# Gram matmuls moved to a float32r hi/lo split, with the low halves stored inside a re-laid-out activation buffer

A Trainium2 kernel in raw Bass, reviewed for correctness before it was run.

## The reference

~~~python
import numpy as np
import jax
import jax.numpy as jnp
def _softmax(x, axis=-1):
    return jax.nn.softmax(x, axis=axis)
def _gelu(x):
    return jax.nn.gelu(x, approximate=True)
def _silu(x):
    return jax.nn.silu(x)
def _sigmoid(x):
    return jax.nn.sigmoid(x)
def _layernorm(x, axis=-1, eps=1e-05):
    m = jnp.mean(x, axis=axis, keepdims=True)
    v = jnp.var(x, axis=axis, keepdims=True)
    return (x - m) / jnp.sqrt(v + eps)
def _scatter_add(tgt, idx, src, axis=0):
    return tgt.at[idx].add(src)
def _segment_sum(src, seg, n):
    return jax.ops.segment_sum(src, seg, n)
kernel_name = 'mk_rec_standalone_d1_rec_r8_511c1a'
def setup_inputs(seed: int=0):
    np.random.seed(seed)
    _w = jnp.asarray
    def _rec_inputs():
        import jax
        import jax.numpy as jnp
        _rk = jax.random.key(seed)
        r_x_dense = -0.00338568 + 1.0005 * jax.random.normal(jax.random.fold_in(_rk, 1), (512, 13), jnp.float32)
        r_x_sparse = jnp.stack([jax.random.randint(jax.random.fold_in(jax.random.fold_in(_rk, 2), 0), (512,), 6, 49999, jnp.int32), jax.random.randint(jax.random.fold_in(jax.random.fold_in(_rk, 2), 1), (512,), 4, 49989, jnp.int32), jax.random.randint(jax.random.fold_in(jax.random.fold_in(_rk, 2), 2), (512,), 0, 49999, jnp.int32), jax.random.randint(jax.random.fold_in(jax.random.fold_in(_rk, 2), 3), (512,), 0, 49991, jnp.int32), jax.random.randint(jax.random.fold_in(jax.random.fold_in(_rk, 2), 4), (512,), 1, 49996, jnp.int32), jax.random.randint(jax.random.fold_in(jax.random.fold_in(_rk, 2), 5), (512,), 1, 6250, jnp.int32), jax.random.randint(jax.random.fold_in(jax.random.fold_in(_rk, 2), 6), (512,), 0, 49994, jnp.int32), jax.random.randint(jax.random.fold_in(jax.random.fold_in(_rk, 2), 7), (512,), 6, 49999, jnp.int32), jax.random.randint(jax.random.fold_in(jax.random.fold_in(_rk, 2), 8), (512,), 0, 6250, jnp.int32), jax.random.randint(jax.random.fold_in(jax.random.fold_in(_rk, 2), 9), (512,), 5, 49999, jnp.int32), jax.random.randint(jax.random.fold_in(jax.random.fold_in(_rk, 2), 10), (512,), 2, 49994, jnp.int32), jax.random.randint(jax.random.fold_in(jax.random.fold_in(_rk, 2), 11), (512,), 5, 49997, jnp.int32), jax.random.randint(jax.random.fold_in(jax.random.fold_in(_rk, 2), 12), (512,), 0, 49999, jnp.int32), jax.random.randint(jax.random.fold_in(jax.random.fold_in(_rk, 2), 13), (512,), 1, 49998, jnp.int32), jax.random.randint(jax.random.fold_in(jax.random.fold_in(_rk, 2), 14), (512,), 1, 49994, jnp.int32), jax.random.randint(jax.random.fold_in(jax.random.fold_in(_rk, 2), 15), (512,), 2, 6250, jnp.int32), jax.random.randint(jax.random.fold_in(jax.random.fold_in(_rk, 2), 16), (512,), 4, 49999, jnp.int32), jax.random.randint(jax.random.fold_in(jax.random.fold_in(_rk, 2), 17), (512,), 0, 6250, jnp.int32), jax.random.randint(jax.random.fold_in(jax.random.fold_in(_rk, 2), 18), (512,), 1, 49998, jnp.int32), jax.random.randint(jax.random.fold_in(jax.random.fold_in(_rk, 2), 19), (512,), 1, 49998, jnp.int32), jax.random.randint(jax.random.fold_in(jax.random.fold_in(_rk, 2), 20), (512,), 2, 49998, jnp.int32), jax.random.randint(jax.random.fold_in(jax.random.fold_in(_rk, 2), 21), (512,), 2, 49995, jnp.int32), jax.random.randint(jax.random.fold_in(jax.random.fold_in(_rk, 2), 22), (512,), 3, 49998, jnp.int32), jax.random.randint(jax.random.fold_in(jax.random.fold_in(_rk, 2), 23), (512,), 2, 49997, jnp.int32), jax.random.randint(jax.random.fold_in(jax.random.fold_in(_rk, 2), 24), (512,), 9, 6250, jnp.int32), jax.random.randint(jax.random.fold_in(jax.random.fold_in(_rk, 2), 25), (512,), 2, 49993, jnp.int32)], axis=1)
        return (r_x_dense, r_x_sparse)
    r_x_dense, r_x_sparse = _rec_inputs()
    def _L0_rec_setup():
        import jax, jax.numpy as jnp
        import numpy as np
        N_DENSE = 13
        N_FIELDS = 26
        VOCAB = 6250
        K = 64
        BATCH = 2048
        HID = N_FIELDS * (N_FIELDS - 1) // 2 + N_FIELDS * K + N_DENSE
        key = jax.random.key(seed)
        ks = jax.random.split(key, 7)
        x_dense = jax.random.normal(ks[0], (BATCH, N_DENSE), dtype=jnp.float32)
        x_sparse = jax.random.randint(ks[1], (BATCH, N_FIELDS), 0, VOCAB)
        lim_e = np.sqrt(6.0 / (VOCAB + K))
        emb_tables = jax.random.uniform(ks[2], (N_FIELDS, VOCAB, K), minval=-lim_e, maxval=lim_e, dtype=jnp.float32)
        lim1 = np.sqrt(1.0 / HID)
        w1 = jax.random.uniform(ks[3], (HID, HID), minval=-lim1, maxval=lim1, dtype=jnp.float32)
        b1 = jax.random.uniform(ks[4], (HID,), minval=-lim1, maxval=lim1, dtype=jnp.float32)
        w2 = jax.random.uniform(ks[5], (HID, 1), minval=-lim1, maxval=lim1, dtype=jnp.float32)
        b2 = jax.random.uniform(ks[6], (1,), minval=-lim1, maxval=lim1, dtype=jnp.float32)
        return {'x_dense': x_dense, 'x_sparse': x_sparse, 'emb_tables': emb_tables, 'w1': w1, 'b1': b1, 'w2': w2, 'b2': b2}
    _L0_rec_all = _L0_rec_setup()
    _L0_rec_in = {k: v for k, v in _L0_rec_all.items() if k in ('emb_tables', 'w1', 'b1', 'w2', 'b2')}
    del _L0_rec_all
    return {'r_x_dense': r_x_dense, 'r_x_sparse': r_x_sparse, 'L0_rec_emb_tables': _L0_rec_in['emb_tables'], 'L0_rec_w1': _L0_rec_in['w1'], 'L0_rec_b1': _L0_rec_in['b1'], 'L0_rec_w2': _L0_rec_in['w2'], 'L0_rec_b2': _L0_rec_in['b2']}
def reference(r_x_dense, r_x_sparse, L0_rec_emb_tables, L0_rec_w1, L0_rec_b1, L0_rec_w2, L0_rec_b2):
    import jax
    import jax.numpy as jnp
    def _L0_rec_ref(x_dense, x_sparse, emb_tables, w1, b1, w2, b2):
        import jax, jax.numpy as jnp
        import numpy as np
        N_DENSE = 13
        N_FIELDS = 26
        VOCAB = 6250
        K = 64
        BATCH = 2048
        HID = N_FIELDS * (N_FIELDS - 1) // 2 + N_FIELDS * K + N_DENSE
        B = x_dense.shape[0]
        field_idx = jnp.arange(N_FIELDS)
        sparse_embed = emb_tables[field_idx[None, :], x_sparse]
        z = sparse_embed.reshape(B, N_FIELDS * K)
        gram = jnp.einsum('bik,bjk->bij', sparse_embed, sparse_embed)
        iu, ju = jnp.triu_indices(N_FIELDS, k=1)
        inner = gram[:, iu, ju]
        dnn_in = jnp.concatenate([x_dense, z, inner], axis=-1)
        h = jax.nn.relu(dnn_in @ w1 + b1)
        out = jax.nn.sigmoid(h @ w2 + b2)
        return out
    y = _L0_rec_ref(r_x_dense, r_x_sparse, L0_rec_emb_tables, L0_rec_w1, L0_rec_b1, L0_rec_w2, L0_rec_b2)
    return y
_drawn_inputs = setup_inputs
def setup_inputs(seed=0):
    import zlib
    import numpy as np
    out = dict(_drawn_inputs(seed))
    spreads = {}
    factors = {'r_x_dense': 5.492,
     'L0_rec_emb_tables': 8.0,
     'L0_rec_w1': 6.258,
     'L0_rec_b1': 8.0,
     'L0_rec_w2': 7.857}
    for name, (base, spread) in spreads.items():
        noise = np.random.default_rng([zlib.crc32(name.encode()), seed]).standard_normal(out[name].shape)
        drawn = base * np.exp(spread * noise) if base else spread * noise
        out[name] = jnp.asarray(drawn.astype(out[name].dtype))
    for name, factor in factors.items():
        out[name] = (out[name] * factor).astype(out[name].dtype)
    return out
~~~

## The kernel before

This version passed the check below.

~~~python
from contextlib import ExitStack
import concourse.bass as bass
from concourse import mybir
ALU = mybir.AluOpType
ACT = mybir.ActivationFunctionType
AX = mybir.AxisListType
F32 = mybir.dt.float32
F32R = mybir.dt.float32r
I32 = mybir.dt.int32
U32 = mybir.dt.uint32
P = 128
BATCH, DENSE, FIELDS, VOCAB, K = 512, 13, 26, 6250, 64
PAIRS = FIELDS * (FIELDS - 1) // 2
HID = DENSE + FIELDS * K + PAIRS
BT = BATCH // P
ZT = FIELDS // 2
ROWS_G = FIELDS * FIELDS
HALF = FIELDS // 2
BLOCK_A = [9, 9, 7]
INNER = [n * HALF for n in BLOCK_A]
IT = len(BLOCK_A)
NT = ZT + IT
INNER_AT = [0, 0, DENSE]
ONES_AT = DENSE + INNER[-1]
KROWS = [P] * ZT + INNER[:-1] + [ONES_AT + 1]
CHUNKS = [[(0, 502), (502, 500)], [(1002, 500), (1502, 500)]]
HALF_AT = [0, 1002]
HALF_W = [1002, 1000]
HW = max(HALF_W)
RAW = 5
HL = 5
GROUPS = P // 4
PER_BANK = 4
ROUNDS = GROUPS // PER_BANK
AUX = 6
LEAD = 3
WARM = 20
FETCH = 14
PIECES = ([(0, t, h) for t in range(ZT) for h in (0, 1)]
          + [(0, t, h) for h in (1, 0) for t in range(ZT, NT)]
          + [(1, t, 1) for t in range(NT)] + [(2, t, 0) for t in range(NT)])
PIECE = {key: n for n, key in enumerate(PIECES)}
CELLS = {(0, 0): {0: 0, 1: 4}, (0, 1): {0: 2},
         (1, 1): {1: 0, 2: 2, 3: 4},
         (2, 0): {2: 0, 3: 2}}
RINGED = [n for n, (ph, t, h) in enumerate(PIECES) if t < ZT]
def products(ph, t):
    return [("product", PIECE[ph, t, h], bt) for h in ((0, 1) if ph == 0 else (2 - ph,)) for bt in CELLS[ph, h]]
def inner_products(ph, h, bt):
    return [("product", PIECE[ph, t, h], bt) for t in range(ZT, NT)]
def mixed(a, b):
    out = []
    for n in range(max(len(a), len(b))):
        out += a[n:n + 1] + b[n:n + 1]
    return out
def make_steps():
    def gram(bt):
        return [("gram", bt, rnd) for rnd in range(ROUNDS)]
    todo = [("transpose", 0, 0)]
    for t in range(ZT - 1):
        p = products(0, t)
        todo += p[:-1] + [("transpose", 0, t + 1)] + p[-1:]
    p = products(0, ZT - 1)
    todo += gram(0) + [("bounce", 0)] + gram(1) + [("bounce", 1), ("constants",)] + p[:2] + [("inner", 0)] + p[2:]
    todo += inner_products(0, 1, 0)
    todo += mixed(inner_products(0, 0, 0), [("transpose", 1, 0), ("inner", 1)])
    todo += mixed(inner_products(0, 0, 1), [("transpose", 1, t) for t in (1, 2, 3)])
    for t in range(ZT - 4):
        p = products(1, t)
        todo += p[:-1] + [("transpose", 1, t + 4)] + p[-1:]
    p = [s for t in range(ZT - 4, ZT) for s in products(1, t)]
    for bt in (2, 3):
        g = gram(bt)
        for n in range(0, ROUNDS, 2):
            todo += [p.pop(0)] + g[n:n + 2]
        todo += [("bounce", bt)]
    todo += p[:4] + [("inner", 2)] + p[4:]
    todo += inner_products(1, 1, 1) + inner_products(1, 1, 2) + [("inner", 3)] + inner_products(1, 1, 3)
    todo += [s for t in range(NT) for s in products(2, t)]
    steps, begun, split, loaded = [], 1 - LEAD, 0, 0
    left = [len(CELLS[ph, h]) for ph, t, h in PIECES]
    bounced = 0
    for step in todo:
        if step[0] == "product":
            begun = max(begun, step[1])
        while True:
            if (split < min(begun + LEAD, len(PIECES) - 1) + 1 and (split < HL or left[split - HL] == 0)
                    and (bounced >= 2 or split not in INNER_FIRST)
                    and (split not in RINGED or RINGED.index(split) < loaded)):
                steps.append(("split", split))
                split += 1
            elif (loaded < len(RINGED) and RINGED[loaded] <= begun + FETCH
                  and (loaded < RAW or RINGED[loaded - RAW] < split)):
                steps.append(("load", loaded))
                loaded += 1
            else:
                break
        steps.append(step)
        if step[0] == "product":
            left[step[1]] -= 1
        bounced += step[0] == "bounce"
    return steps
INNER_FIRST = [n for n, (ph, t, h) in enumerate(PIECES) if ph == 0 and t >= ZT]
STEPS = make_steps()
PRODUCTS = [s[1:] for s in STEPS if s[0] == "product"]
TRANSPOSES = [s[1:] for s in STEPS if s[0] == "transpose"]
SPLITS = [s for s in STEPS if s[0] in ("transpose", "inner")]
GRAMS = [s[1:] for s in STEPS if s[0] == "gram"]
AUX_USES = [[s for s in STEPS if s[0] in ("transpose", "gram") and s[2] % 2 == b] for b in range(2)]
COMPLETE = {}
for _k, (_n, _bt) in enumerate(PRODUCTS):
    if PIECES[_n][1] == NT - 1:
        COMPLETE[_k] = (PIECES[_n][0], CELLS[PIECES[_n][0], PIECES[_n][2]][_bt])
DRAINS = list(COMPLETE.values())
def split_count(bt, t):
    return SPLITS.index(("transpose", bt // 2, t) if t < ZT else ("inner", bt)) + 1
def transposed_count(pair, t):
    return TRANSPOSES.index((pair, t)) + 1
def gram_count(bt, rnd):
    return GRAMS.index((bt, rnd)) + 1
def products_through(n):
    return max(k for k, p in enumerate(PRODUCTS) if p[0] == n) + 1
def build(nc, x_dense, x_sparse, emb, w1, b1, w2, b2, w_rows, out, gram_dram):
    with ExitStack() as ctx:
        def sb(name, shape, dt):
            return ctx.enter_context(nc.sbuf_tensor(name, shape, dt))
        def sem(name):
            return ctx.enter_context(nc.semaphore(name))
        x_idx = sb("x_idx", [P, BT, FIELDS], I32)
        field_base = sb("field_base", [P, BT, FIELDS], I32)
        wrap = sb("wrap", [P, BT, FIELDS], F32)
        wrapped = sb("wrapped", [P, BT, FIELDS], F32)
        clamped = sb("clamped", [P, BT, FIELDS], F32)
        row_idx = sb("row_idx", [P, BT, FIELDS], U32)
        w_row_idx = sb("w_row_idx", [P, IT], U32)
        dense = sb("dense", [P, BT, DENSE], F32)
        ones = sb("ones", [P, P], F32)
        ident = sb("ident", [P, P], F32)
        E = sb("E", [P, ZT, 2, 2, K], F32)
        ET = sb("ET", [P, GROUPS, 4, 32], F32)
        G = sb("G", [P, FIELDS, P], F32)
        x_in = sb("x_in", [P, BT, IT, P], F32)
        x_hi = sb("x_hi", [P, NT, BATCH], F32R)
        x_lo = sb("x_lo", [P, NT, BATCH], F32R)
        w_raw = sb("w_raw", [P, RAW, HW], F32)
        w_in = sb("w_in", [P, IT, HID], F32)
        w_hi = sb("w_hi", [P, HL, HW], F32R)
        w_lo = sb("w_lo", [P, HL, HW], F32R)
        w2_all = sb("w2_all", [P, HID], F32)
        b2_all = sb("b2_all", [P, 1], F32)
        parts = sb("parts", [P, BT, 4], F32)
        logit = sb("logit", [P, BT], F32)
        result = sb("result", [P, BT], F32)
        bank = [ctx.enter_context(nc.psum_tensor(f"bank{n}", [P, 512], F32)) for n in range(8)]
        idx_landed = sem("idx_landed")
        base_ready = sem("base_ready")
        idx_step = sem("idx_step")
        idx_ready = sem("idx_ready")
        w_row_idx_landed = sem("w_row_idx_landed")
        bias_landed = sem("bias_landed")
        consts_landed = sem("consts_landed")
        dense_landed = sem("dense_landed")
        ones_ready = sem("ones_ready")
        ident_ready = sem("ident_ready")
        et_pad_ready = sem("et_pad_ready")
        ones_row_ready = sem("ones_row_ready")
        w_in_landed = sem("w_in_landed")
        e_landed = [sem(f"e_landed{t}") for t in range(ZT)]
        w_landed = [sem(f"w_landed{n}") for n in range(RAW)]
        dense_transposed = sem("dense_transposed")
        dense_copied = sem("dense_copied")
        e_transposed = sem("e_transposed")
        et0_ready = sem("et0_ready")
        et1_ready = sem("et1_ready")
        x_hi_ready = sem("x_hi_ready")
        x_split = sem("x_split")
        w_hi_ready = sem("w_hi_ready")
        w_split = sem("w_split")
        products_done = sem("products_done")
        drained = sem("drained")
        gram_done = sem("gram_done")
        g_copied_act = sem("g_copied_act")
        g_copied_dve = sem("g_copied_dve")
        g_stored = sem("g_stored")
        x_in_landed = [sem(f"x_in_landed{bt}") for bt in range(BT)]
        logit_ready = sem("logit_ready")
        result_ready = sem("result_ready")
        out_stored = sem("out_stored")
        emb_rows = emb.rearrange("f v k -> (f v) k")
        z_rows = w1[DENSE:DENSE + FIELDS * K, :].rearrange("(t p) n -> t p n", p=P)
        def w_source(n):
            ph, t, h = PIECES[n]
            if t < ZT:
                return w_raw[0:P, RINGED.index(n) % RAW, 0:HALF_W[h]]
            return w_in[0:KROWS[t], t - ZT, HALF_AT[h]:HALF_AT[h] + HALF_W[h]]
        def w_parts(n):
            ph, t, h = PIECES[n]
            return (w_hi[0:KROWS[t], n % HL, 0:HALF_W[h]], w_lo[0:KROWS[t], n % HL, 0:HALF_W[h]])
        def x_parts(pair, t):
            b = slice(2 * pair * P, (2 * pair + 2) * P)
            return x_hi[:, t, b], x_lo[:, t, b]
        INNER_PARTS = [(KROWS[ZT], slice(0, IT - 1)), (KROWS[NT - 1], slice(IT - 1, IT))]
        def x_inner_parts(bt, rows, tiles):
            b = slice(bt * P, (bt + 1) * P)
            return [x[0:rows, ZT + tiles.start:ZT + tiles.stop, b] for x in (x_hi, x_lo)]
        def et_view(src, r, f):
            return src[64 * f:64 * f + 64, r * P:(r + 1) * P].rearrange("k (s g) -> k s g", s=4)
        def et_place(r, t, f):
            return ET[64 * r:64 * r + 64, :, :, 2 * t + f].rearrange("k g s -> k s g")
        def gram_view(src, s):
            v = src[32 * s:32 * s + FIELDS, 0:PER_BANK * 4 * FIELDS]
            return v.rearrange("i (g s j) -> i g s j", g=PER_BANK, s=4)[:, :, s, :]
        def gram_place(r, s, rnd):
            v = G[32 * r:32 * r + FIELDS, :, 32 * s + PER_BANK * rnd:32 * s + PER_BANK * (rnd + 1)]
            return v.rearrange("i j g -> i g j")
        block = ctx.enter_context(nc.Block())
        @block.sync
        def _(sp):
            sp.dma_start(x_idx[:], x_sparse.rearrange("(p t) f -> p t f", t=BT)).then_inc(idx_landed, 16)
            for step in STEPS:
                if step[0] == "load":
                    m = step[1]
                    ph, t, h = PIECES[RINGED[m]]
                    if m == 4:
                        sp.wait_ge(e_landed[0], 64)
                    if m >= RAW:
                        sp.wait_ge(w_split, RINGED[m - RAW] + 1)
                    sp.dma_start(w_source(RINGED[m]), z_rows[t, :, HALF_AT[h]:HALF_AT[h] + HALF_W[h]])\
                      .then_inc(w_landed[m % RAW], 16)
                    if m == RAW - 1:
                        sp.dma_start(w_in[ONES_AT:ONES_AT + 1, IT - 1, :], b1.rearrange("(a n) -> a n", a=1))\
                          .then_inc(bias_landed, 16)
                if step[0] == "constants":
                    sp.dma_start(w2_all[:], w2.rearrange("n o -> (o n)").partition_broadcast(P))\
                      .then_inc(consts_landed, 16)
                    sp.dma_start(b2_all[:], b2.partition_broadcast(P)).then_inc(consts_landed, 16)
                if step[0] == "bounce":
                    bt = step[1]
                    r = bt % 2
                    sp.wait_ge(g_copied_act, gram_count(bt, ROUNDS - 1))
                    sp.wait_ge(g_copied_dve, gram_count(bt, ROUNDS - 1))
                    sp.dma_start(gram_dram[bt].rearrange("(i j) b -> i j b", i=FIELDS), G[32 * r:32 * r + FIELDS])\
                      .then_inc(g_stored, 16)
                    sp.wait_ge(g_stored, 16 * (bt + 1))
                    if bt == 0:
                        sp.wait_ge(ones_row_ready, 1)
                    a0 = 0
                    for m, n in enumerate(BLOCK_A):
                        flat = gram_dram[bt, (FIELDS + 1) * a0:(FIELDS + 1) * (a0 + n), :]
                        sp.dma_start(x_in[INNER_AT[m]:INNER_AT[m] + INNER[m], bt, m, :],
                                     flat.rearrange("(a d) b -> a d b", a=n)[:, 1:1 + HALF, :])\
                          .then_inc(x_in_landed[bt], 16)
                        a0 += n
            sp.wait_ge(result_ready, 1)
            sp.dma_start(out.rearrange("(p t) o -> p (t o)", t=BT), result[:]).then_inc(out_stored, 16)
            sp.wait_ge(out_stored, 16)
        @block.gpsimd
        def _(pool):
            nc.gpsimd.iota(field_base[:], [[0, BT], [VOCAB, FIELDS]], base=0, channel_multiplier=0)\
              .then_inc(base_ready, 1)
            nc.gpsimd.memset(ones[:], 1.0).then_inc(ones_ready, 1)
            nc.gpsimd.memset(ET[:, :, :, FIELDS:32], 0.0).then_inc(et_pad_ready, 1)
            pool.wait_ge(ones_ready, 1)
            nc.gpsimd.affine_select(out=ident[:], in_=ones[:], compare_op=ALU.is_equal, fill=0.0, base=0,
                                    pattern=[[-1, P]], channel_multiplier=1).then_inc(ident_ready, 1)
            pool.wait_ge(idx_ready, 1)
            for pair in range(2):
                for t in range(ZT):
                    if pair == 1:
                        pool.wait_ge(e_transposed, transposed_count(0, t))
                    for r in range(2):
                        for f in range(2):
                            at = row_idx[:, 2 * pair + r, 2 * t + f:2 * t + f + 1]
                            nc.gpsimd.indirect_dma_start(
                                out=E[:, t, r, f, :], out_offset=None, in_=emb_rows,
                                in_offset=bass.IndirectOffsetOnAxis(ap=at, axis=0)).then_inc(e_landed[t], 16)
                if pair == 0:
                    pool.wait_ge(w_row_idx_landed, 16)
                    for m in range(IT):
                        n = INNER_AT[m] + INNER[m]
                        nc.gpsimd.indirect_dma_start(
                            out=w_in[0:n, m, :], out_offset=None, in_=w1,
                            in_offset=bass.IndirectOffsetOnAxis(ap=w_row_idx[0:n, m:m + 1], axis=0))\
                          .then_inc(w_in_landed, 16)
        @block.scalar
        def _(act):
            act.dma_start(dense[:], x_dense.rearrange("(p t) d -> p t d", t=BT))\
               .then_inc(dense_landed, 16)
            act.dma_start(w_row_idx[:], w_rows).then_inc(w_row_idx_landed, 16)
            act.wait_ge(dense_transposed, 1)
            nc.scalar.copy(x_in[0:DENSE, :, IT - 1, :],
                           bank[AUX][0:DENSE, :].rearrange("p (a b) -> p a b", a=BT)).then_inc(dense_copied, 1)
            for step in STEPS:
                if step[0] == "split":
                    n = step[1]
                    if PIECES[n][1] < ZT:
                        m = RINGED.index(n)
                        act.wait_ge(w_landed[m % RAW], 16 * (m // RAW + 1))
                    else:
                        act.wait_ge(w_in_landed, 16 * IT)
                        act.wait_ge(bias_landed, 16)
                    if n >= HL:
                        act.wait_ge(products_done, products_through(n - HL))
                    nc.scalar.copy(w_parts(n)[0], w_source(n)).then_inc(w_hi_ready, 1)
                if step[0] == "transpose":
                    pair, t = step[1:]
                    src = bank[AUX + t % 2]
                    act.wait_ge(e_transposed, transposed_count(pair, t))
                    nc.scalar.copy(x_parts(pair, t)[0], src[:, 0:2 * P]).then_inc(x_hi_ready, 1)
                    if pair == 1:
                        act.wait_ge(gram_done, gram_count(1, ROUNDS - 1))
                    for r in ((0,), (0, 1))[pair]:
                        for f in range(2):
                            last = nc.scalar.copy(et_place(r, t, f), et_view(src, r, f))
                    last.then_inc(et0_ready, 1)
                if step[0] == "gram":
                    bt, rnd = step[1:]
                    act.wait_ge(gram_done, gram_count(bt, rnd))
                    if bt >= 2:
                        act.wait_ge(g_stored, 16 * (bt - 1))
                    for s in (0, 1):
                        last = nc.scalar.copy(gram_place(bt % 2, s, rnd), gram_view(bank[AUX + rnd % 2], s))
                    last.then_inc(g_copied_act, 1)
                if step[0] == "inner":
                    bt = step[1]
                    act.wait_ge(x_in_landed[bt], 16 * IT)
                    if bt == 0:
                        act.wait_ge(dense_copied, 1)
                        act.wait_ge(ones_row_ready, 1)
                    for rows, tiles in INNER_PARTS:
                        last = nc.scalar.copy(x_inner_parts(bt, rows, tiles)[0], x_in[0:rows, bt, tiles, :])
                    last.then_inc(x_hi_ready, 1)
            act.wait_ge(logit_ready, 1)
            act.wait_ge(consts_landed, 32)
            nc.scalar.activation(result[:], logit[:], ACT.Sigmoid, bias=b2_all[:, 0:1]).then_inc(result_ready, 1)
        @block.vector
        def _(dve):
            dve.wait_ge(idx_landed, 16)
            nc.vector.tensor_scalar(wrap[:], x_idx[:], 0.0, float(VOCAB), ALU.is_lt, ALU.mult).then_inc(idx_step, 1)
            dve.wait_ge(idx_step, 1)
            nc.vector.tensor_tensor(wrapped[:], x_idx[:], wrap[:], ALU.add).then_inc(idx_step, 1)
            dve.wait_ge(idx_step, 2)
            nc.vector.tensor_scalar(clamped[:], wrapped[:], 0.0, float(VOCAB - 1), ALU.max, ALU.min)\
              .then_inc(idx_step, 1)
            dve.wait_ge(idx_step, 3)
            dve.wait_ge(base_ready, 1)
            nc.vector.tensor_tensor(row_idx[:], clamped[:], field_base[:], ALU.add).then_inc(idx_ready, 1)
            nc.vector.memset(x_in[96:ONES_AT + 1, :, IT - 1, :], 1.0).then_inc(ones_row_ready, 1)
            for step in STEPS:
                if step[0] == "split":
                    n = step[1]
                    dve.wait_ge(w_hi_ready, n + 1)
                    hi, lo = w_parts(n)
                    nc.vector.tensor_tensor(lo, w_source(n), hi.bitcast(F32), ALU.subtract).then_inc(w_split, 1)
                if step[0] == "transpose":
                    pair, t = step[1:]
                    dve.wait_ge(x_hi_ready, SPLITS.index(step) + 1)
                    dve.wait_ge(et0_ready, transposed_count(pair, t))
                    hi, lo = x_parts(pair, t)
                    nc.vector.tensor_tensor(lo, bank[AUX + t % 2][:, 0:2 * P], hi.bitcast(F32), ALU.subtract)\
                      .then_inc(x_split, 1)
                    if pair == 0:
                        for f in range(2):
                            last = nc.vector.tensor_copy(et_place(1, t, f), et_view(bank[AUX + t % 2], 1, f))
                        last.then_inc(et1_ready, 1)
                if step[0] == "gram":
                    bt, rnd = step[1:]
                    dve.wait_ge(gram_done, gram_count(bt, rnd))
                    if bt >= 2:
                        dve.wait_ge(g_stored, 16 * (bt - 1))
                    for s in (2, 3):
                        last = nc.vector.tensor_copy(gram_place(bt % 2, s, rnd), gram_view(bank[AUX + rnd % 2], s))
                    last.then_inc(g_copied_dve, 1)
                if step[0] == "inner":
                    bt = step[1]
                    dve.wait_ge(x_hi_ready, SPLITS.index(step) + 1)
                    for rows, tiles in INNER_PARTS:
                        hi, lo = x_inner_parts(bt, rows, tiles)
                        last = nc.vector.tensor_tensor(lo, x_in[0:rows, bt, tiles, :], hi.bitcast(F32), ALU.subtract)
                    last.then_inc(x_split, 1)
                if step[0] == "product" and PIECES[step[1]][1] == NT - 1:
                    n, bt = step[1:]
                    ph, t, h = PIECES[n]
                    if (ph, CELLS[ph, h][bt]) == DRAINS[0]:
                        dve.wait_ge(consts_landed, 32)
                    dve.wait_ge(products_done, PRODUCTS.index((n, bt)) + 1)
                    for q, (at, width) in enumerate(CHUNKS[h]):
                        cell = bank[CELLS[ph, h][bt] + q][:, 0:width]
                        nc.vector.scalar_tensor_tensor(
                            out=cell, in0=cell, scalar=0.0, in1=w2_all[:, at:at + width], op0=ALU.max,
                            op1=ALU.mult, accum_out=parts[:, bt, 2 * h + q:2 * h + q + 1]).then_inc(drained, 1)
            dve.wait_ge(drained, 2 * len(DRAINS))
            nc.vector.tensor_reduce(logit[:], parts[:], AX.X, ALU.add).then_inc(logit_ready, 1)
        @block.tensor
        def _(pe):
            pe.wait_ge(ident_ready, 1)
            pe.wait_ge(dense_landed, 16)
            for bt in range(BT):
                last = nc.tensor.transpose(bank[AUX][0:DENSE, bt * P:(bt + 1) * P], dense[:, bt, :], ident[:])
            last.then_inc(dense_transposed, 1)
            for n in range(WARM):
                nc.tensor.matmul(bank[0][:, 0:P], ident[:], ones[:], start=True, stop=True)
            def wait_aux(step):
                uses = AUX_USES[step[2] % 2]
                n = uses.index(step)
                if n == 0:
                    if step[2] % 2 == 0:
                        pe.wait_ge(dense_copied, 1)
                elif uses[n - 1][0] == "transpose":
                    pair, t = uses[n - 1][1:]
                    if pair == 0:
                        pe.wait_ge(et1_ready, transposed_count(pair, t))
                    else:
                        pe.wait_ge(x_split, split_count(2 * pair, t))
                else:
                    pe.wait_ge(g_copied_act, gram_count(*uses[n - 1][1:]))
                    pe.wait_ge(g_copied_dve, gram_count(*uses[n - 1][1:]))
            for step in STEPS:
                if step[0] == "transpose":
                    pair, t = step[1:]
                    pe.wait_ge(e_landed[t], 64 * (pair + 1))
                    wait_aux(step)
                    for r in range(2):
                        last = nc.tensor.transpose(bank[AUX + t % 2][:, r * P:(r + 1) * P],
                                                   E[:, t, r, :, :].rearrange("p f k -> p (f k)"), ident[:])
                    last.then_inc(e_transposed, 1)
                if step[0] == "gram":
                    bt, rnd = step[1:]
                    r = bt % 2
                    wait_aux(step)
                    if rnd == 0:
                        if bt == 1:
                            pe.wait_ge(et1_ready, ZT)
                        else:
                            pe.wait_ge(et0_ready, ZT * (bt // 2 + 1))
                        if bt == 0:
                            pe.wait_ge(et_pad_ready, 1)
                    for q in range(PER_BANK):
                        e = ET[64 * r:64 * r + 64, PER_BANK * rnd + q]
                        last = nc.tensor.matmul(
                            bank[AUX + rnd % 2][:, q * 4 * FIELDS:(q + 1) * 4 * FIELDS],
                            e.rearrange("k s f -> k (s f)"), e[:, :, 0:FIELDS], start=True, stop=True)
                    last.then_inc(gram_done, 1)
                if step[0] == "product":
                    n, bt = step[1:]
                    ph, t, h = PIECES[n]
                    b0 = CELLS[ph, h][bt]
                    pe.wait_ge(w_split, n + 1)
                    pe.wait_ge(x_split, split_count(bt, t))
                    if t == 0 and ph > 0:
                        pe.wait_ge(drained, 2 * (DRAINS.index((ph - 1, b0)) + 1))
                    hi, lo = w_parts(n)
                    xh = x_hi[0:KROWS[t], t, bt * P:(bt + 1) * P]
                    xl = x_lo[0:KROWS[t], t, bt * P:(bt + 1) * P]
                    for m, (x, w) in enumerate(((xh, hi), (xh, lo), (xl, hi))):
                        for q, (at, width) in enumerate(CHUNKS[h]):
                            cols = slice(at - HALF_AT[h], at - HALF_AT[h] + width)
                            last = nc.tensor.matmul(bank[b0 + q][:, 0:width], x, w[:, cols],
                                                    start=(t == 0 and m == 0), stop=(t == NT - 1 and m == 2))
                    last.then_inc(products_done, 1)
def kernel(r_x_dense, r_x_sparse, L0_rec_emb_tables, L0_rec_w1, L0_rec_b1, L0_rec_w2, L0_rec_b2):
    import numpy as np
    import concourse.bacc as bacc
    from concourse.bass_utils import run_bass_kernel_spmd
    triu = {}
    for i in range(FIELDS):
        for j in range(i + 1, FIELDS):
            triu[i, j] = DENSE + FIELDS * K + len(triu)
    w_rows = np.zeros((P, IT), np.uint32)
    w_rows[0:DENSE, IT - 1] = np.arange(DENSE)
    a0 = 0
    for m, n in enumerate(BLOCK_A):
        for a in range(n):
            for d in range(HALF):
                i, j = divmod((FIELDS + 1) * (a0 + a) + d + 1, FIELDS)
                w_rows[INNER_AT[m] + a * HALF + d, m] = triu[min(i, j), max(i, j)]
        a0 += n
    arrays = {
        "x_dense": np.ascontiguousarray(r_x_dense), "x_sparse": np.ascontiguousarray(r_x_sparse),
        "emb": np.ascontiguousarray(L0_rec_emb_tables), "w1": np.ascontiguousarray(L0_rec_w1),
        "b1": np.ascontiguousarray(L0_rec_b1), "w2": np.ascontiguousarray(L0_rec_w2),
        "b2": np.ascontiguousarray(L0_rec_b2), "w_rows": w_rows,
    }
    nc = bacc.Bacc("TRN2", target_bir_lowering=False, num_devices=1)
    args = [nc.dram_tensor(name, a.shape, mybir.dt.from_np(a.dtype), kind="ExternalInput").ap()
            for name, a in arrays.items()]
    out = nc.dram_tensor("out", (BATCH, 1), F32, kind="ExternalOutput").ap()
    gram_dram = nc.dram_tensor("gram_dram", (BT, ROWS_G, P), F32, kind="Internal").ap()
    build(nc, *args, out, gram_dram)
    return run_bass_kernel_spmd(nc, [arrays], core_ids=[0]).results[0]["out"]
~~~

## The change

The pairwise Gram products move from plain float32 matmuls to three float32r matmuls per group (hi·hi, hi·lo, lo·hi), the split that the dense layer already uses. To avoid extra SBUF, the activations become one tensor `x` laid out by batch tile, so each batch tile's 4096 words have exactly the shape of the transposed embeddings. The low half for the first pair of tiles borrows tile 3 before tile 3 is filled. The low half for the second pair borrows tile 0 after its last product, and the second pair's transposes are scheduled later to allow this.

~~~diff
--- before.py
+++ after.py
@@ -62,10 +62,10 @@
         todo += p[:-1] + [("transpose", 0, t + 1)] + p[-1:]
     p = products(0, ZT - 1)
     todo += gram(0) + [("bounce", 0)] + gram(1) + [("bounce", 1), ("constants",)] + p[:2] + [("inner", 0)] + p[2:]
     todo += inner_products(0, 1, 0)
-    todo += mixed(inner_products(0, 0, 0), [("transpose", 1, 0), ("inner", 1)])
-    todo += mixed(inner_products(0, 0, 1), [("transpose", 1, t) for t in (1, 2, 3)])
+    todo += inner_products(0, 0, 0) + [("inner", 1)]
+    todo += mixed(inner_products(0, 0, 1), [("transpose", 1, t) for t in range(3)]) + [("transpose", 1, 3)]
     for t in range(ZT - 4):
         p = products(1, t)
         todo += p[:-1] + [("transpose", 1, t + 4)] + p[-1:]
     p = [s for t in range(ZT - 4, ZT) for s in products(1, t)]
@@ -111,8 +111,9 @@
 for _k, (_n, _bt) in enumerate(PRODUCTS):
     if PIECES[_n][1] == NT - 1:
         COMPLETE[_k] = (PIECES[_n][0], CELLS[PIECES[_n][0], PIECES[_n][2]][_bt])
 DRAINS = list(COMPLETE.values())
+FIRST_TILE_DONE = max(k for k, p in enumerate(PRODUCTS) if p[1] == 0) + 1
 def split_count(bt, t):
     return SPLITS.index(("transpose", bt // 2, t) if t < ZT else ("inner", bt)) + 1
 def transposed_count(pair, t):
     return TRANSPOSES.index((pair, t)) + 1
@@ -136,13 +137,12 @@
         dense = sb("dense", [P, BT, DENSE], F32)
         ones = sb("ones", [P, P], F32)
         ident = sb("ident", [P, P], F32)
         E = sb("E", [P, ZT, 2, 2, K], F32)
-        ET = sb("ET", [P, GROUPS, 4, 32], F32)
+        ET_hi = sb("ET_hi", [P, GROUPS, 4, 32], F32R)
         G = sb("G", [P, FIELDS, P], F32)
         x_in = sb("x_in", [P, BT, IT, P], F32)
-        x_hi = sb("x_hi", [P, NT, BATCH], F32R)
-        x_lo = sb("x_lo", [P, NT, BATCH], F32R)
+        x = sb("x", [P, BT, 2, NT, P], F32R)
         w_raw = sb("w_raw", [P, RAW, HW], F32)
         w_in = sb("w_in", [P, IT, HID], F32)
         w_hi = sb("w_hi", [P, HL, HW], F32R)
         w_lo = sb("w_lo", [P, HL, HW], F32R)
@@ -169,8 +169,9 @@
         w_landed = [sem(f"w_landed{n}") for n in range(RAW)]
         dense_transposed = sem("dense_transposed")
         dense_copied = sem("dense_copied")
         e_transposed = sem("e_transposed")
+        bank_read = sem("bank_read")
         et0_ready = sem("et0_ready")
         et1_ready = sem("et1_ready")
         x_hi_ready = sem("x_hi_ready")
         x_split = sem("x_split")
@@ -196,18 +197,20 @@
         def w_parts(n):
             ph, t, h = PIECES[n]
             return (w_hi[0:KROWS[t], n % HL, 0:HALF_W[h]], w_lo[0:KROWS[t], n % HL, 0:HALF_W[h]])
         def x_parts(pair, t):
-            b = slice(2 * pair * P, (2 * pair + 2) * P)
-            return x_hi[:, t, b], x_lo[:, t, b]
+            return [x[:, 2 * pair:2 * pair + 2, part, t, :] for part in range(2)]
+        ET_lo = [x[:, bt].rearrange("p a t b -> p (a t b)").rearrange("p (g s f) -> p g s f", g=GROUPS, s=4)
+                 for bt in (BT - 1, 0)]
         INNER_PARTS = [(KROWS[ZT], slice(0, IT - 1)), (KROWS[NT - 1], slice(IT - 1, IT))]
         def x_inner_parts(bt, rows, tiles):
-            b = slice(bt * P, (bt + 1) * P)
-            return [x[0:rows, ZT + tiles.start:ZT + tiles.stop, b] for x in (x_hi, x_lo)]
+            return [x[0:rows, bt, part, ZT + tiles.start:ZT + tiles.stop, :] for part in range(2)]
         def et_view(src, r, f):
             return src[64 * f:64 * f + 64, r * P:(r + 1) * P].rearrange("k (s g) -> k s g", s=4)
-        def et_place(r, t, f):
-            return ET[64 * r:64 * r + 64, :, :, 2 * t + f].rearrange("k g s -> k s g")
+        def et_lo_view(pair, r, t, f):
+            return x[64 * f:64 * f + 64, 2 * pair + r, 1, t, :].bitcast(F32).rearrange("k (s g) -> k s g", s=4)
+        def et_place(et, r, t, f):
+            return et[64 * r:64 * r + 64, :, :, 2 * t + f].rearrange("k g s -> k s g")
         def gram_view(src, s):
             v = src[32 * s:32 * s + FIELDS, 0:PER_BANK * 4 * FIELDS]
             return v.rearrange("i (g s j) -> i g s j", g=PER_BANK, s=4)[:, :, s, :]
         def gram_place(r, s, rnd):
@@ -258,9 +261,10 @@
         def _(pool):
             nc.gpsimd.iota(field_base[:], [[0, BT], [VOCAB, FIELDS]], base=0, channel_multiplier=0)\
               .then_inc(base_ready, 1)
             nc.gpsimd.memset(ones[:], 1.0).then_inc(ones_ready, 1)
-            nc.gpsimd.memset(ET[:, :, :, FIELDS:32], 0.0).then_inc(et_pad_ready, 1)
+            nc.gpsimd.memset(ET_hi[:, :, :, FIELDS:32].bitcast(F32), 0.0).then_inc(et_pad_ready, 1)
+            nc.gpsimd.memset(ET_lo[0][:, :, :, FIELDS:32].bitcast(F32), 0.0).then_inc(et_pad_ready, 1)
             pool.wait_ge(ones_ready, 1)
             nc.gpsimd.affine_select(out=ident[:], in_=ones[:], compare_op=ALU.is_equal, fill=0.0, base=0,
                                     pattern=[[-1, P]], channel_multiplier=1).then_inc(ident_ready, 1)
             pool.wait_ge(idx_ready, 1)
@@ -308,11 +312,17 @@
                     act.wait_ge(e_transposed, transposed_count(pair, t))
                     nc.scalar.copy(x_parts(pair, t)[0], src[:, 0:2 * P]).then_inc(x_hi_ready, 1)
                     if pair == 1:
                         act.wait_ge(gram_done, gram_count(1, ROUNDS - 1))
+                        act.wait_ge(products_done, FIRST_TILE_DONE)
                     for r in ((0,), (0, 1))[pair]:
                         for f in range(2):
-                            last = nc.scalar.copy(et_place(r, t, f), et_view(src, r, f))
+                            last = nc.scalar.copy(et_place(ET_hi, r, t, f), et_view(src, r, f))
+                    last.then_inc(bank_read, 1)
+                    act.wait_ge(x_split, SPLITS.index(step) + 1)
+                    for r in range(2):
+                        for f in range(2):
+                            last = nc.scalar.copy(et_place(ET_lo[pair], r, t, f), et_lo_view(pair, r, t, f))
                     last.then_inc(et0_ready, 1)
                 if step[0] == "gram":
                     bt, rnd = step[1:]
                     act.wait_ge(gram_done, gram_count(bt, rnd))
@@ -354,15 +364,15 @@
                     nc.vector.tensor_tensor(lo, w_source(n), hi.bitcast(F32), ALU.subtract).then_inc(w_split, 1)
                 if step[0] == "transpose":
                     pair, t = step[1:]
                     dve.wait_ge(x_hi_ready, SPLITS.index(step) + 1)
-                    dve.wait_ge(et0_ready, transposed_count(pair, t))
+                    dve.wait_ge(bank_read, transposed_count(pair, t))
                     hi, lo = x_parts(pair, t)
                     nc.vector.tensor_tensor(lo, bank[AUX + t % 2][:, 0:2 * P], hi.bitcast(F32), ALU.subtract)\
                       .then_inc(x_split, 1)
                     if pair == 0:
                         for f in range(2):
-                            last = nc.vector.tensor_copy(et_place(1, t, f), et_view(bank[AUX + t % 2], 1, f))
+                            last = nc.vector.tensor_copy(et_place(ET_hi, 1, t, f), et_view(bank[AUX + t % 2], 1, f))
                         last.then_inc(et1_ready, 1)
                 if step[0] == "gram":
                     bt, rnd = step[1:]
                     dve.wait_ge(gram_done, gram_count(bt, rnd))
@@ -428,19 +438,19 @@
                     bt, rnd = step[1:]
                     r = bt % 2
                     wait_aux(step)
                     if rnd == 0:
+                        pe.wait_ge(et0_ready, ZT * (bt // 2 + 1))
+                        if bt == 0:
+                            pe.wait_ge(et_pad_ready, 2)
                         if bt == 1:
                             pe.wait_ge(et1_ready, ZT)
-                        else:
-                            pe.wait_ge(et0_ready, ZT * (bt // 2 + 1))
-                        if bt == 0:
-                            pe.wait_ge(et_pad_ready, 1)
                     for q in range(PER_BANK):
-                        e = ET[64 * r:64 * r + 64, PER_BANK * rnd + q]
-                        last = nc.tensor.matmul(
-                            bank[AUX + rnd % 2][:, q * 4 * FIELDS:(q + 1) * 4 * FIELDS],
-                            e.rearrange("k s f -> k (s f)"), e[:, :, 0:FIELDS], start=True, stop=True)
+                        hi, lo = (et[64 * r:64 * r + 64, PER_BANK * rnd + q] for et in (ET_hi, ET_lo[bt // 2]))
+                        for m, (a, b) in enumerate(((hi, hi), (hi, lo), (lo, hi))):
+                            last = nc.tensor.matmul(
+                                bank[AUX + rnd % 2][:, q * 4 * FIELDS:(q + 1) * 4 * FIELDS],
+                                a.rearrange("k s f -> k (s f)"), b[:, :, 0:FIELDS], start=(m == 0), stop=(m == 2))
                     last.then_inc(gram_done, 1)
                 if step[0] == "product":
                     n, bt = step[1:]
                     ph, t, h = PIECES[n]
@@ -449,14 +459,13 @@
                     pe.wait_ge(x_split, split_count(bt, t))
                     if t == 0 and ph > 0:
                         pe.wait_ge(drained, 2 * (DRAINS.index((ph - 1, b0)) + 1))
                     hi, lo = w_parts(n)
-                    xh = x_hi[0:KROWS[t], t, bt * P:(bt + 1) * P]
-                    xl = x_lo[0:KROWS[t], t, bt * P:(bt + 1) * P]
-                    for m, (x, w) in enumerate(((xh, hi), (xh, lo), (xl, hi))):
+                    x_hi, x_lo = (x[0:KROWS[t], bt, part, t, :] for part in range(2))
+                    for m, (a, w) in enumerate(((x_hi, hi), (x_hi, lo), (x_lo, hi))):
                         for q, (at, width) in enumerate(CHUNKS[h]):
                             cols = slice(at - HALF_AT[h], at - HALF_AT[h] + width)
-                            last = nc.tensor.matmul(bank[b0 + q][:, 0:width], x, w[:, cols],
+                            last = nc.tensor.matmul(bank[b0 + q][:, 0:width], a, w[:, cols],
                                                     start=(t == 0 and m == 0), stop=(t == NT - 1 and m == 2))
                     last.then_inc(products_done, 1)
 def kernel(r_x_dense, r_x_sparse, L0_rec_emb_tables, L0_rec_w1, L0_rec_b1, L0_rec_w2, L0_rec_b2):
     import numpy as np
~~~

## The check

The check is the build for the chip, then a run in the instruction-level simulator with its race detector on. The run must end, and the outputs must be finite and agree with the reference within bounds. The ways it can end:

A. it passes
B. a data race: two accesses to the same memory (SBUF, PSUM or DRAM) that nothing orders, a PSUM bank conflict among them
C. a semaphore race: a wait that different increments can meet, or an increment or clear that is not ordered with a wait and can change what the wait sees
D. deadlock or hang: instructions wait on each other for ever, whether the build finds the cycle, the simulator stops, or the run times out
E. NaN or inf turns up in an output or on the way
F. wrong values: finite, but they differ from the reference by more than the check allows
G. a read of memory that was never written or still holds another tile's data, or an access out of bounds
H. the build refuses the kernel: no space, an operand or instruction that the hardware rules do not allow, or a check of the builder such as low-precision accumulation
I. the chip stops the program with an error

## The review, before the run

**Schedule and deadlock.** The product order is unchanged; only `("inner", 1)` and transposes (1,0) to (1,2) move. All products with `bt` 0 precede transpose (1,0), so `act.wait_ge(products_done, FIRST_TILE_DONE)` looks backwards only. `("inner", 1)` still precedes `inner_products(0, 0, 1)`. The new ACT wait on `x_split` needs DVE at the same step, and DVE needs only `x_hi_ready` and `bank_read`, both posted earlier in that step. No cycle found.

**Counts.** `bank_read` and `et0_ready` rise once per transpose, 26 in all. Grams wait for 13 or 26. `et_pad_ready` reaches 2 and is awaited as 2. `x_split` has one producer, in `SPLITS` order. Safe.

**AUX banks.** ACT reads the bank, then posts `bank_read`. DVE waits for it and posts `x_split` or `et1_ready`, which `wait_aux` awaits. ACT's later copies read SBUF only. Safe.

**`ET_lo[0]` in `x[:, 3]`.** The x_hi copy of pair 1 comes before the explicit `gram_done` wait. ACT and DVE have both already waited for gram (1,7) in their gram steps, so the overwrite is ordered. The GpSimd pad memset is ordered through PE. Safe.

**`ET_lo[1]` in `x[:, 0]`.** The `FIRST_TILE_DONE` wait covers PE's reads. DVE's accesses are covered through `x_split` and PE. Nothing writes tile 0 afterwards except the ET_lo copies. No race.

**PSUM accumulation.** Each `q` group finishes its three matmuls before the next `start`. The Trainium skill's page "PSUM — Partial Sum Buffer" says a first matmul clears the bank's bits but not its data, so finished groups survive. Safe.

**Space.** `ET_hi` takes 16 KiB and `x` 64 KiB per partition, the same total as before.

**Initialisation, the least trusted place.** The stationary operand is `a.rearrange("k s f -> k (s f)")`, all 128 columns, pad columns f = 26..31 included. Pads are zeroed in `ET_hi` and `ET_lo[0]` only. `ET_lo[1]` relies on leftovers in `x[:, 0]`.

- Word `g*128 + s*32 + f` of `ET_lo` is `x[:, 0, part, t, b]` with `g = 16*part + t` and `b = 32*s + f`.
- Tiles t = 0..12 are written on all 128 partitions.
- Inner tiles are not. `KROWS` ends in 117, 117, 105, and `x_inner_parts(bt, rows, tiles)` writes only `x[0:rows, ...]`.
- For g = 13, 14, 29, 30, partitions 117..127 were never written. For g = 15, 31, partitions 105..127 were never written.
- The ET_lo copies fill f = 0..25 there and leave f = 26..31 untouched.

Gram bt = 2 uses partitions 0..63, all written. Gram bt = 3 uses 64..127. In round 3, which covers g = 12..15, the (lo, hi) matmul at g = 13 loads NaN-filled words as weights. Output rows 32s+26..32s+31 become NaN in PSUM. Round 7 repeats this.

`gram_view` reads only rows 32s..32s+25, and the moving operand stops at `0:FIELDS`, so the final output would stay finite. A simulator that objects to non-finite intermediate results stops at that matmul. The earlier version zeroed exactly these unread pads, which suggests they matter.

**Build doubts.** `x_parts` now has shape [128, 2, 128], while the PSUM side is still `src[:, 0:2 * P]`, [128, 256]. The copy and the subtract therefore mix shapes with equal element counts; the existing dense copy rearranged explicitly. The pads are memset through `.bitcast(F32)` into tensors that matmuls read as float32r. Either could be refused, but neither is certain. The K = 64 float32r matmul from partition 64 is also new.

**Numerics.** `ET_lo` copies values already rounded to float32r, so the copy adds no error. The dropped lo·lo term matches the accepted product path.

Chances: A 0.26, B 0.04, C 0.01, D 0.02, E 0.36, F 0.03, G 0.11, H 0.16, I 0.01.

Forecast: E

## The result

The version read memory that it had not written, or went out of bounds.

~~~text
RuntimeError: Attempt to read data for sbuf tensor x (id: 20) accessed memory that's partially uninitialized
~~~

## The repair

A later version passed the same check. Against the failing version:

~~~diff
--- before.py
+++ after.py
@@ -163,6 +163,7 @@
         ones_ready = sem("ones_ready")
         ident_ready = sem("ident_ready")
         et_pad_ready = sem("et_pad_ready")
+        x_rows_ready = sem("x_rows_ready")
         ones_row_ready = sem("ones_row_ready")
         w_in_landed = sem("w_in_landed")
         e_landed = [sem(f"e_landed{t}") for t in range(ZT)]
@@ -335,6 +336,7 @@
                     bt = step[1]
                     act.wait_ge(x_in_landed[bt], 16 * IT)
                     if bt == 0:
+                        act.wait_ge(x_rows_ready, 1)
                         act.wait_ge(dense_copied, 1)
                         act.wait_ge(ones_row_ready, 1)
                     for rows, tiles in INNER_PARTS:
@@ -355,6 +357,7 @@
             dve.wait_ge(idx_step, 3)
             dve.wait_ge(base_ready, 1)
             nc.vector.tensor_tensor(row_idx[:], clamped[:], field_base[:], ALU.add).then_inc(idx_ready, 1)
+            nc.vector.memset(x[96:P, 0, :, ZT:NT, :].bitcast(F32), 0.0).then_inc(x_rows_ready, 1)
             nc.vector.memset(x_in[96:ONES_AT + 1, :, IT - 1, :], 1.0).then_inc(ones_row_ready, 1)
             for step in STEPS:
                 if step[0] == "split":
~~~

## Which parts matter

Each of these was run through the same check:

- only the part of the repair at lines 166 to 166 (from `ones_row_ready = sem("ones_row_ready")`) of the failing version: read memory that it had not written, or went out of bounds, as before
- the repair without its part at lines 338 to 338 (from `act.wait_ge(dense_copied, 1)`) of the failing version: passed the check
- the repair without its part at lines 358 to 358 (from `nc.vector.memset(x_in[96:ONES_AT + 1, :, IT - 1, :], 1.0).then_inc(one`) of the failing version: deadlocked ("DeadlockException: Deadlock detected! / simulate(): machine quiescent with 23 timeline(s) still parked — deadlock: /   core 0 I-130: parked on SemWait { wait: SyncWait { sync_type: semaphore, id: 141, ant_name: Some("w_split"), wait_mode: sem_ge_imm, wait_value: Some(33), wait_reg: None }, receive_overhead_ns: 0 }")

## Why

**The fault.** The low half for the second pair of batch tiles is not a buffer of its own. `ET_lo = [... for bt in (BT - 1, 0)]` lays `ET_lo[1]` over `x[:, 0]`. The pad columns are cleared only by `nc.gpsimd.memset(ET_hi[:, :, :, FIELDS:32]...)` and `nc.gpsimd.memset(ET_lo[0][:, :, :, FIELDS:32]...)`. `ET_lo[1]` gets no memset, so its pads hold whatever tile 0 left there.

**What tile 0 left.** Per partition, word `g*128 + s*32 + f` of the view is `x[:, 0, part, t, b]` with g = 16·part + t and b = 32s + f.

- Tiles t = 0..12 were written on all 128 partitions.
- The inner tiles were written only by `x_inner_parts(bt, rows, tiles)` on `x[0:rows, ...]`, with 117 rows for t = 13 and 14 and 105 rows for t = 15.
- Partitions 117..127 of groups 13, 14, 29, 30 and partitions 105..127 of groups 15, 31 were therefore never written as activations.
- The `et_place(ET_lo[pair], ...)` copies later fill columns 2t + f = 0..25. Columns 26..31 stay unwritten on those partitions.

**The read.** Gram bt = 2 uses partitions 0..63, all written. Gram bt = 3 uses 64..127.

By count, its first bad read is at g = 4·3 + 1 = 13, that is round 3, q = 1. The second matmul there takes `b[:, :, 0:FIELDS]` of the low half, which is written. The third takes the low half as `a.rearrange("k s f -> k (s f)")`, all 128 columns. That operand has 64·128 = 8192 words, of which 11·4·6 = 264 were never written. This fits "partially uninitialized" and the tensor name `x`. The message names neither instruction nor group, so that position comes from counting.

**The repair.** `nc.vector.memset(x[96:P, 0, :, ZT:NT, :].bitcast(F32), 0.0)` writes both parts of tile 0's three inner tiles on partitions 96..127, which covers every gap above. The inner split later overwrites the rows it owns.

- The semaphore declaration alone left the same failure.
- The repair without `act.wait_ge(x_rows_ready, 1)` passed, so the memset with its semaphore is what cures. The ACT wait is not needed for this check. ACT still waits for `ones_row_ready` in the same branch, and that is posted by the next Vector memset.
- The repair without the memset deadlocked, because nothing then raises `x_rows_ready`. That run says nothing about the read.

**The deadlock.** In `STEPS` order the holder comes first: ACT stops at `("inner", 0)` on `x_rows_ready`. DVE stops at the same step on `x_hi_ready`, so `w_split` stops growing.

The printed waiter wants `w_split` ≥ 33, which is piece 32 = (1, 0, 1). Its split lies after `("inner", 0)`. SP does no work in the inner step and can run ahead to load m = 31, which waits for `RINGED[26] + 1` = 33. PE would stop earlier, at the first inner product of tile 0. So the line fits SP waiting on DVE, which waits on ACT. The engine is inferred, since the message does not name it.

**Cure or silence.** The memset makes the read defined but does not zero every pad: in other groups the pads keep stale activations. That is harmless, because stationary column 32s + f feeds only output row 32s + f, and `gram_view` reads rows 32s..32s+25 only. The values that reach the output are the same either way. The memset makes the operand well defined; it does not correct a wrong result.

## On a chip

By the code, the result on a chip would not change: the unwritten words feed only PSUM rows 32s+26..32s+31, which `gram_view` never reads. This rests on the kernel's code and on "TensorE: Matmul & The Clock Gate" of the Trainium skill, which defines a matmul as `lhsT.T @ rhs`. No chip run is shown, so on this evidence only the checker objects.

## The review in hindsight

The review found the cause. It worked out the word mapping, the missing rows 117..127 and 105..127, the untouched columns 26..31, and the third matmul at g = 13 in gram bt = 3. It then forecast E and gave G 0.11.

The step that went wrong is the one from "the (lo, hi) matmul at g = 13 loads NaN-filled words as weights" to "A simulator that objects to non-finite intermediate results stops at that matmul." It assumed that the load of unwritten words would be allowed and that the stop would come from the arithmetic after it. Its own list already said those words "were never written", so the earliest event in its chain is a read of unwritten memory, before any product exists. Ordering load before multiply at that one instruction points to G.

The build doubts about mixed shapes in `x_parts` and the bitcast pad memsets did not materialise: the failing version reached a run-time read, and the repaired version passed with those lines unchanged.

## What to carry to other kernels

When a buffer is moved on top of another one, list which words the old tenant wrote, partition by partition, and compare them with every word the new reader loads, pad columns included. For each alias, check what replaces a memset that covered the separate buffer. Filling the old tenant's unwritten rows, as here, leaves stale data in the other pads, so check also that no pad value reaches an output that is used; where one can, the pads need clearing after the old tenant's last read, in an order that the semaphores enforce. This check refused an operand with unwritten words although the outputs they feed are never used.
